# A change to a kernel

A Trainium2 kernel in raw Bass. Each change is traced through the code before it is run; then its result is given, and at the end why.

## The inputs

From the reference program:

~~~python
kernel_name = 'mk_gnn_resnorm_d2_gnn_r8_31c97c'
~~~

The reference program's inputs, by name, type and shape:

~~~text
x: float32 [12500, 64]
src: int32 [400000]
dst: int32 [400000]
edge_attr_64: float32 [400000, 64]
L0_gnn_u: float32 [16, 64]
L0_gnn_W1: float32 [128, 64]
L0_gnn_b1: float32 [64]
L0_gnn_g1: float32 [64]
L0_gnn_be1: float32 [64]
L0_gnn_W2: float32 [128, 64]
L0_gnn_b2: float32 [64]
L0_gnn_g2: float32 [64]
L0_gnn_be2: float32 [64]
L1_gnn_W: float32 [64, 64]
L1_gnn_b: float32 [64]
L1_gnn_eps: float32 []
~~~

## The kernel

This version passes the check below. Parts that the changes do not touch are left out, as marked.

~~~python
import concourse.bass as bass
from concourse import mybir
from contextlib import ExitStack
class Chain:
    def __init__(self, engine, sem, base=0):
        self.engine, self.sem, self.base, self.n = engine, sem, base, 0
    def link(self, instruction):
        self.n += 1
        instruction.then_inc(self.sem, 1)
        self.engine.wait_ge(self.sem, self.base + self.n)
def reuse(engine, sem, n):
    if not (isinstance(n, int) and n == 0):
        engine.wait_ge(sem, n)
def at(k, each, offset):
    return k * each + offset
def wait_at(engine, sem, k, each, offset):
    if not isinstance(k, int) or k * each + offset > 0:
        engine.wait_ge(sem, k * each + offset)
# ... lines 19 to 25 left out
def gnn_kernel(nc, x, src, dst, edge, W1, b1, g1, be1, W2, b2, g2, be2, W3, b3, eps1, out):
# ... lines 27 to 31 left out
    AX = mybir.AxisListType.X
    ds = bass.ds
    P = 128
    NODES, D = x.shape
    EDGES = edge.shape[0]
    EPS = 1e-5
    TG = 5
    EG = TG * P
    S = 5
    G = EDGES // EG
    SB = G // S
    WIN = 48
    NW = -(-NODES // WIN)
    HC = TG * D
    NP = 125
# ... lines 47 to 49 left out
    PT = S * CT
# ... lines 51 to 53 left out
    BODY = 4 * S
# ... lines 55 to 71 left out
    with ctx:
# ... lines 73 to 75 left out
        def sem(name):
            in_use.append(nc.alloc_semaphore(name))
            return in_use[-1]
# ... lines 79 to 87 left out
        gathered_x = [ctx.enter_context(nc.semaphore(f"gathered_x{s}")) for s in range(2 * S)]
        gathered_x1 = [ctx.enter_context(nc.semaphore(f"gathered_x1{s}")) for s in range(2 * S)]
        gathered_general = ctx.enter_context(nc.semaphore("gathered_general"))
        table = sb(ctx, "table", [P, NODES + WIN])
# ... lines 92 to 97 left out
        ident = sb(ctx, "ident", [P, P])
        halves = sb(ctx, "halves", [P, P])
        window = sb(ctx, "window", [P, WIN])
# ... lines 101 to 117 left out
        PS = ctx.enter_context(nc.psum_tensor("PS", [P, 8, 512], fp32))
# ... lines 119 to 135 left out
        def load_windows(dve, i):
            dve.load(window_regs, base_row[0:1, ds(i, 1), 0:S].rearrange("o a q -> o (a q)"))
        def windows_of_turn(dve):
            return [dve.snap(reg, min_val=0, max_val=NODES - 1) for reg in window_regs]
        def index_tiles(rows):
            return rows[:, :].bitcast(fp32).rearrange("sb (q p j) -> sb q j p", q=S, j=TG)
        def turn_indices(pe, n, q, tiles, put):
            for j in range(TG):
                to = banks(2 * (n % 2), 2, P, TG * P)[:, j * P:j * P + SB]
                last = nc.tensor.transpose(to, tiles[:, q, j, :], ident[0:SB, 0:SB])
            last.then_inc(put, 1)
# ... lines 147 to 155 left out
        with ExitStack() as here:
# ... lines 157 to 162 left out
            with ExitStack() as prep:
                src_rows = sb(prep, "src_rows", [SB, S * EG], int32)
                iota_i = sb(prep, "iota_i", [P, WIN], int32)
# ... lines 166 to 173 left out
                with nc.Block() as block:
# ... lines 175 to 191 left out
                    def _(pool):
                        nc.gpsimd.memset(ident[:, :], 0.0).then_inc(s_zero, 1)
                        pool.wait_ge(s_zero, 1)
                        nc.gpsimd.affine_select(out=ident[:, :], in_=ident[:, :], compare_op=ALU.not_equal,
# ... lines 196 to 201 left out
                        nc.gpsimd.iota(iota_i[:, :], pattern=[[1, WIN]], base=0,
# ... lines 203 to 231 left out
            RING = 2 * S
            Z = sb(here, "Z", [P, RING, TG, 2 * D])
# ... lines 234 to 241 left out
            hot = sb(here, "hot_a", [P, 5, 2, TG, WIN], bf16)
# ... lines 243 to 254 left out
            e_loaded = [sem(f"e_loaded{r}") for r in range(RING)]
            gathered = gathered_x
# ... lines 257 to 269 left out
            with nc.Block() as block:
                @block.sync
                def _(sp):
                    def body(k, slots):
                        for s in range(slots):
                            wait_at(sp, rows_done, k, BODY, s + 1 - RING)
                            sp.dma_start(Z[:, s % RING, :, D:2 * D], edge_v[at(k, BODY, s)]).then_inc(e_loaded[s % RING], 16)
# ... lines 277 to 279 left out
                def _(pool):
                    for g in range(G):
                        r = g % RING
                        if g >= RING:
                            pool.wait_ge(rows_done, g + 1 - RING)
                            carry_wait(pool)
                        for j in range(TG):
# ... lines 287 to 290 left out
                            ).then_inc(gathered[r], 16)
                @block.tensor
                def _(pe):
# ... lines 294 to 299 left out
                    for c in range(0, G, 512):
                        n = min(512, G - c)
                        last = nc.tensor.matmul(PS[:, 4 + c // 512, 0:n], ones_row[:, :],
                                                base_f[0:1, c:c + n], start=True, stop=True)
                    last.then_inc(base_put, 1)
                    pe.wait_ge(s_w, 16 * WEIGHTS)
                    nc.tensor.transpose(PS[:, 6, 0:D], W3_sb[:, :, :].rearrange("o a i -> o (a i)"),
                                        ident[0:D, 0:D]).then_inc(w3_put, 1)
# ... lines 308 to 311 left out
                    def turn_rows(k, s):
                        r = s % RING
                        wait_at(pe, zt_taken, k, BODY, s - 1)
                        pe.wait_ge(e_loaded[r], at(k, 32, 16 * (s // RING) + 16))
                        pe.wait_ge(gathered[r], at(k, 32 * TG, 16 * TG * (s // RING) + 16 * TG))
                        for j in range(TG):
                            last = nc.tensor.transpose(banks(2 * (s % 2), 2, P, EG)[:, j * P:(j + 1) * P],
                                                       Z[:, r, j, :], ident[:, :])
                        last.then_inc(rows_done, 1)
                    def dense(k, s, alone):
                        q, ab = s // 2, s % 2
                        bank = 4 + 2 * (q % 2)
                        pe.wait_ge(zt_taken, at(k, BODY, s + 1))
                        if ab == 0:
                            wait_at(pe, h_ready, k, 10, q - 1)
                        for c in range(2):
                            nc.tensor.matmul(PS[ab * D:(ab + 1) * D, bank + c, 0:HC], W1_sb[:, :],
                                             ZT[:, s % 2, c * HC:(c + 1) * HC], start=True, stop=True)
                        if alone:
                            nc.tensor.matmul(PS[D:P, bank, 0:HC], W1_sb[:, :], ZT[:, s % 2, HC:2 * HC],
                                             start=True, stop=True)
                        pe.wait_ge(hot_ready, at(k, BODY, s + 1))
                        for j in range(TG):
                            last = nc.tensor.matmul(PS[0:D, bank + ab, HC:HC + WIN], ones_bf[:, :],
                                                    hot[:, q % 5, ab, j, :], start=(j == 0), stop=(j == TG - 1))
                        last.then_inc(dense_done, 1)
# ... lines 338 to 353 left out
                def _(act):
                    def store(k, q):
                        act.wait_ge(h_ready, at(k, 10, q + 1))
                        act.dma_start(h_dram[ds(at(k, BODY, 2 * q), 2)].rearrange("g f c -> (g f) c"),
                                      h_ring[:, q % 5, :]).then_inc(h_stored[q % 5], 16)
                    def body(k, slots):
                        for s in range(slots):
                            act.wait_ge(rows_done, at(k, BODY, s + 1))
                            wait_at(act, dense_done, k, BODY, s - 1)
                            act.activation(ZT[:, s % 2, :], banks(2 * (s % 2), 2, P, EG), ACT.Copy).then_inc(zt_taken, 1)
                            if s % 2 == 1 and not (isinstance(k, int) and k == 0 and s == 1):
# ... lines 365 to 374 left out
                def _(dve):
# ... lines 376 to 394 left out
                    chain.link(nc.vector.tensor_scalar(most[:, :], most[:, :], float(WIN - 1), None, ALU.is_gt))
                    chain.link(nc.vector.tensor_scalar(least[:, :], least[:, :], 0.0, None, ALU.is_lt))
                    nc.vector.tensor_tensor(bad[:, :], most[:, :], least[:, :], ALU.add).then_inc(bad_ready, 1)
                    for c in (0, D):
                        last = nc.vector.tensor_tensor(halves[:, c:c + D], ident[:, 0:D], ident[:, D:P], ALU.add)
                    chain.link(last)
# ... lines 401 to 407 left out
                    def one_hot(k, s):
                        wait_at(dve, dense_done, k, BODY, s + 1 - 10)
                        nc.vector.tensor_tensor(
                            hot[:, s // 2 % 5, s % 2, :, :], window[:, :].unsqueeze(1).to_broadcast([P, TG, WIN]),
                            rel5[:, ds(at(k, BODY, s), 1), :].rearrange("p g t -> p (g t)").unsqueeze(2)
                            .to_broadcast([P, TG, WIN]), ALU.is_equal).then_inc(hot_ready, 1)
                    def count(k, s, firsts):
                        wait_at(dve, count_added, k, BODY, s)
                        nc.vector.tensor_tensor(table[0:D, ds(firsts[s % S], WIN)], table[0:D, ds(firsts[s % S], WIN)],
                                                PS[0:D, 4 + s % 4, HC:HC + WIN], ALU.add).then_inc(count_added, 1)
                    def pair(k, q, firsts):
                        bank = 4 + 2 * (q % 2)
                        dve.wait_ge(dense_done, at(k, BODY, 2 * q + 2))
                        for c in range(2):
                            nc.vector.bn_stats(stats[:, ds(at(k, 120, 12 * q + 6 * c), 6)],
                                               PS[:, bank + c, 0:HC]).then_inc(stats_done, 1)
                        for s in (2 * q, 2 * q + 1):
                            count(k, s, firsts[s // S])
                        wait_at(dve, h_stored[q % 5], k, 32, 16 * (q // 5))
                        nc.vector.tensor_scalar(h_ring[:, q % 5, :].rearrange("p (c e) -> p c e", c=2),
                                                PS[:, bank:bank + 2, 0:HC], b1c[:, :], None,
                                                ALU.add).then_inc(h_ready, 1)
                    def body(k, slots):
                        firsts = {}
                        for q in range(slots // 2):
                            for t in range(-(-2 * q // S), (2 * q + 1) // S + 1):
                                firsts[t] = load_pair_windows(dve, at(k, 4, t), t % 2)
                            one_hot(k, 2 * q + 2)
                            pair(k, q, firsts)
                            if 2 * q + 3 < slots or slots == BODY:
                                one_hot(k, 2 * q + 3)
                        if slots < BODY:
# ... lines 440 to 442 left out
                            nc.vector.bn_stats(stats[:, 6 * (G - 1):6 * G], PS[:, bank, 0:HC]).then_inc(stats_done, 1)
                            count(k, 2 * q, firsts[0])
                            dve.wait_ge(h_stored[q % 5], 32 * k)
                            nc.vector.tensor_scalar(h_ring[0:D, q % 5, :].rearrange("p (c e) -> p c e", c=2),
                                                    PS[0:D, bank:bank + 2, 0:HC], b1c[0:D, :], None,
                                                    ALU.add).then_inc(h_ready, 1)
                    one_hot(0, 0)
                    one_hot(0, 1)
# ... lines 451 to 458 left out
                    nc.vector.tensor_tensor(var[:, :], moments[:, 1:2], off[:, :], ALU.add).then_inc(var_in, 1)
# ... lines 460 to 464 left out
                    chain.link(nc.vector.tensor_tensor(mean[:, :], mean[:, :], b1c[:, :], ALU.add))
# ... lines 466 to 468 left out
        def pass_b(here):
            hT = sb(here, "hT", [P, 5, EG])
            mT = sb(here, "mT", [P, 5, EG])
            msg = sb(here, "msg", [P, 5, TG, 2, D])
            hot = sb(here, "hot", [P, 5, 2, TG, WIN])
# ... lines 474 to 480 left out
            added = sem("added")
# ... lines 482 to 485 left out
            with nc.Block() as block:
                @block.sync
                def _(sp):
                    def body(k, slots):
                        for q in range(slots // 2):
                            wait_at(sp, silu_done, k, 10, q + 1 - 5)
                            sp.dma_start(hT[:, q % 5, :], h_dram[ds(at(k, BODY, 2 * q), 2)].rearrange("g f c -> (g f) c")
# ... lines 493 to 497 left out
                def _(act):
                    def silu(k, q, parts):
                        act.wait_ge(h_loaded[q % 5], at(k, 32, 16 * (q // 5) + 16))
# ... lines 501 to 503 left out
                    def take(k, q, slots):
                        act.wait_ge(turned, at(k, 10, q + 1))
                        wait_at(act, summed, k, 10, q + 1 - 5)
                        act.activation(msg[:, q % 5, DVE_TILES:TG, 0:slots, :], turned_rows(q, 1)[:, :, 0:slots, :],
# ... lines 508 to 517 left out
                def _(pe):
                    def turn_rows(k, q, parts):
                        pe.wait_ge(silu_done, at(k, 10, q + 1))
                        wait_at(pe, rows_dve, k, 10, q - 1)
                        wait_at(pe, rows_act, k, 10, q - 1)
                        for j in range(TG):
                            by_act = int(j >= DVE_TILES)
                            n = j - by_act * DVE_TILES
                            last = nc.tensor.transpose(PS[:, 2 * (q % 2) + by_act, n * P:n * P + parts],
                                                       mT[0:parts, q % 5, j * P:(j + 1) * P], ident[0:parts, 0:parts])
                        last.then_inc(turned, 1)
                    def segment_sum(k, q, slots):
                        for j in range(TG):
                            last = nc.tensor.matmul(
                                PS[0:slots * D, 4 + 2 * (q % 2), 0:slots * WIN].rearrange("p (a w) -> p a w", a=slots),
                                msg[:, q % 5, j, 0:slots, :].rearrange("p a c -> p (a c)"),
                                hot[:, q % 5, 0:slots, j, :], start=(j == 0), stop=(j == TG - 1))
                        last.then_inc(summed, 1)
                    def body(k, slots):
                        for q in range(slots // 2):
                            turn_rows(k, q + 1, D if slots < BODY and q + 1 == slots // 2 else P)
                            pe.wait_ge(rows_dve, at(k, 10, q + 1))
                            pe.wait_ge(rows_act, at(k, 10, q + 1))
                            pe.wait_ge(hot_ready, at(k, 10, q + 1))
                            wait_at(pe, added, k, BODY, 2 * q - 2)
                            segment_sum(k, q, 2)
                        if slots < BODY:
# ... lines 545 to 547 left out
                            pe.wait_ge(added, 2 * PAIRS - 2)
# ... lines 549 to 552 left out
                def _(dve):
                    def one_hot(k, q, slots):
                        wait_at(dve, summed, k, 10, q + 1 - 5)
                        nc.vector.tensor_tensor(
                            hot[:, q % 5, 0:slots, :, :].rearrange("p g t w -> p (g t) w"),
                            window[:, :].unsqueeze(1).to_broadcast([P, slots * TG, WIN]),
                            rel5[:, ds(at(k, BODY, 2 * q), slots), :].rearrange("p g t -> p (g t)").unsqueeze(2)
                            .to_broadcast([P, slots * TG, WIN]), ALU.is_equal).then_inc(hot_ready, 1)
                    def take(k, q, slots):
                        dve.wait_ge(turned, at(k, 10, q + 1))
                        wait_at(dve, summed, k, 10, q + 1 - 5)
                        nc.vector.tensor_copy(msg[:, q % 5, 0:DVE_TILES, 0:slots, :],
                                              turned_rows(q, 0)[:, :, 0:slots, :]).then_inc(rows_dve, 1)
                    def add(k, s, firsts):
                        dve.wait_ge(summed, at(k, 10, s // 2 + 1))
                        wait_at(dve, added, k, BODY, s)
                        first = firsts[s // S][s % S]
                        own = PS[s % 2 * D:(s % 2 + 1) * D, 4 + s % 4 // 2 * 2, s % 2 * WIN:(s % 2 + 1) * WIN]
                        nc.vector.tensor_tensor(table[D:P, ds(first, WIN)], table[D:P, ds(first, WIN)], own,
                                                ALU.add).then_inc(added, 1)
                    def body(k, slots):
                        firsts = {} if isinstance(k, int) and k == 0 else {-1: pair_windows(dve, 1)}
                        for q in range(slots // 2):
                            one_hot(k, q + 1, 1 if slots < BODY and q + 1 == slots // 2 else 2)
                            take(k, q, 2)
                            for s in (2 * q - 2, 2 * q - 1):
                                if s >= 0 and s % S == 0:
                                    firsts[s // S] = load_pair_windows(dve, at(k, 4, s // S), s // S % 2)
                                if s >= 0 or -1 in firsts:
                                    add(k, s, firsts)
                        if slots < BODY:
                            q = slots // 2
                            take(k, q, 1)
                            for s in (2 * q - 2, 2 * q - 1, 2 * q):
                                add(k, s, firsts)
                    one_hot(0, 0, 2)
# ... lines 589 to 591 left out
        def outside(dve, chain, cur, rel, base, parts):
            one = cur[:, 1, :]
            chain.link(nc.vector.tensor_scalar(cur[:, 0, :], rel, 0.0, None, ALU.is_lt))
            chain.link(nc.vector.tensor_scalar(one, rel, float(WIN - 1), None, ALU.is_gt))
            chain.link(nc.vector.tensor_tensor(cur[:, 0, :], cur[:, 0, :], one, ALU.add))
            chain.link(nc.vector.tensor_scalar(one, rel, base, 1.0, ALU.add, ALU.add))
            chain.link(nc.vector.tensor_tensor(cur[:, 0, :], cur[:, 0, :], one, ALU.mult))
            chain.link(nc.vector.tensor_scalar(cur[:, 0, :], cur[:, 0, :], -1.0, None, ALU.add))
        with ExitStack() as here:
            h_slot = sb(here, "h_slot", [D, EG])
            silu_slot = sb(here, "silu_slot", [D, EG])
            msg = sb(here, "msg_g", [P, TG, 2 * D])
            hot = sb(here, "hot_g", [P, TG, WIN])
# ... lines 605 to 608 left out
            msg_ready = sem("gb_msg_ready")
            hot_ready = sem("gb_hot_ready")
            summed = sem("gb_summed")
            added = sem("gb_added")
# ... lines 613 to 615 left out
            with nc.Block() as block:
# ... lines 617 to 632 left out
                def _(pe):
                    with pe.If(pe.value_load(flag[0:1, 0:1], min_val=0, max_val=1) > 0):
# ... lines 635 to 637 left out
                        with pe.Fori(0, G) as g:
                            pe.wait_ge(silu_done, g + 2)
                            pe.wait_ge(msg_ready, g + 1)
                            carry_wait(pe)
                            for j in range(TG):
                                last = nc.tensor.transpose(PS[:, 2, j * D:(j + 1) * D],
                                                           silu_slot[:, j * P:(j + 1) * P], ident[0:D, 0:D])
                            last.then_inc(turned, 1)
                            pe.wait_ge(msg_ready, g + 2)
                            carry_wait(pe)
                            with pe.Fori(0, NW) as w:
                                pe.wait_ge(hot_ready, g * NW + w + 1)
                                pe.wait_ge(added, g * NW + w + 1)
                                for j in range(TG):
                                    last = nc.tensor.matmul(PS[:, 1, 0:WIN], msg[:, j, :], hot[:, j, :],
                                                            start=(j == 0), stop=(j == TG - 1))
                                last.then_inc(summed, 1)
                @block.vector
                def _(dve):
                    with dve.If(dve.value_load(flag[0:1, 0:1], min_val=0, max_val=1) > 0):
                        nc.vector.memset(msg[:, :, 0:D], 1.0).then_inc(ones_set, 1)
                        dve.sem_inc(added, 1)
                        dve.sem_inc(moved_on, 1)
                        dve.sem_inc(msg_ready, 1)
                        with dve.Fori(0, G) as g:
                            chain = Chain(dve, gb_chain, g * 6)
                            dve.wait_ge(turned, g + 2)
                            nc.vector.tensor_copy(msg[:, :, D:2 * D],
                                                  PS[:, 2, 0:HC].rearrange("p (t c) -> p t c", c=D)
                                                  ).then_inc(msg_ready, 1)
# ... lines 668 to 671 left out
                            with dve.Fori(0, NW) as w:
                                dve.wait_ge(summed, g * NW + w + 1)
                                dve.wait_ge(moved_on, g * NW + w + 1)
                                nc.vector.tensor_tensor(
                                    hot[:, :, :], window[:, :].unsqueeze(1).to_broadcast([P, TG, WIN]),
                                    cur[:, 0, :].unsqueeze(2).to_broadcast([P, TG, WIN]),
                                    ALU.is_equal).then_inc(hot_ready, 1)
                                dve.wait_ge(hot_ready, g * NW + w + 1)
                                nc.vector.tensor_scalar(cur[:, 0, :], cur[:, 0, :], -float(WIN), None,
                                                        ALU.add).then_inc(moved_on, 1)
                                dve.wait_ge(summed, g * NW + w + 2)
                                dve.wait_ge(added, g * NW + w + 1)
                                nc.vector.tensor_tensor(table[:, ds(w * WIN, WIN)], table[:, ds(w * WIN, WIN)],
                                                        PS[:, 1, 0:WIN], ALU.add).then_inc(added, 1)
# ... lines 686 to 689 left out
        def norm_vector(dve, turned, sm, square, mean, var):
# ... lines 691 to 694 left out
            def turn(i):
# ... lines 696 to 698 left out
                nc.vector.tensor_tensor(z, z, banks(0, 3, NP, PT * D).rearrange("p (t c) -> p t c", c=D),
                                        ALU.add).then_inc(sm["z_ready"], 1)
# ... lines 701 to 706 left out
                if not isinstance(i, int):
# ... lines 708 to 731 left out
        def norm_turn_back(pe, i, s, sm, act_ring, act_ready, act_turned):
# ... lines 733 to 736 left out
            for t in range(CT):
                n = s * CT + t
                last = nc.tensor.transpose(banks(0, 3, NP, PT * D)[:, n * D:(n + 1) * D],
                                           act_ring[:, s, t * NP:(t + 1) * NP], ident[0:D, 0:D])
            last.then_inc(act_turned[s], 1)
        clear_semaphores()
        with ExitStack() as here:
            QUARTER = NODES // 4
# ... lines 745 to 782 left out
            def x1_tiles(half, s, a, b):
                return x1_halves[half][:, s * CT + a:s * CT + b, :]
# ... lines 785 to 788 left out
            with nc.Block() as block:
                @block.sync
                def _(sp):
# ... lines 792 to 799 left out
                    def turn(i, half, n):
                        for s in range(S):
                            sp.wait_ge(x1_ready[s], i + 1)
                            sp.dma_start(x1_v[:, ds((i * S + s) * (CT * D), CT * D)],
                                         x1_tiles(half, s, 0, CT).rearrange("p t c -> p (t c)")
                                         ).then_inc(x1_stored[half][s], 16)
# ... lines 806 to 811 left out
                def _(pool):
# ... lines 813 to 822 left out
                    sums = table[D:P, 3 * QUARTER:NODES]
                    pool.wait_ge(shares_in[3], 16)
                    nc.gpsimd.tensor_tensor(sums, sums, shares[D:P, 3, :], ALU.mult).then_inc(last_mean_done, 1)
# ... lines 826 to 828 left out
                def _(pe):
                    def turn(i):
                        for s in range(S):
# ... lines 832 to 834 left out
                            for u in range(2):
                                last = nc.tensor.transpose(PS[:, s, u * NP:(u + 1) * NP],
                                                           x_ring[:, s, 2 * u:2 * u + 2, :].rearrange("p t c -> p (t c)"),
                                                           ident[0:NP, 0:NP])
                            last.then_inc(x_turned[s], 1)
# ... lines 840 to 846 left out
                    def turn(i):
                        for s in range(S):
                            if not isinstance(i, int):
# ... lines 850 to 864 left out
                    def turn(i, half, n):
                        for s in range(S):
# ... lines 867 to 869 left out
                            for u in range(2):
                                last = nc.tensor.transpose(PS[:, s, u * NP:(u + 1) * NP],
                                                           x1_tiles(half, s, 2 * u, 2 * u + 2)
                                                           .rearrange("p t c -> p (t c)"), ident[0:NP, 0:NP])
                            last.then_inc(x1_turned[s], 1)
# ... lines 875 to 884 left out
                                act.activation(x_rows(i, s, odd), x_put(s, odd), ACT.Copy).then_inc(xT_ready[s], 1)
                    turn(0)
                    with act.Fori(1, PIECES) as i:
                        turn(i)
                    def turn(i):
                        for s in range(S):
                            act.wait_ge(h2_put, i * S + s + 1)
                            carry_wait(act)
                            act.activation(table_t[0:D, ds((i * S + s) * CT, CT), :],
                                           PS[0:D, s, 0:CN].rearrange("f (t p) -> f t p", t=CT),
                                           ACT.Identity, bias=b2c[:, :]).then_inc(h2_ready, 1)
                    turn(0)
                    with act.Fori(1, PIECES) as i:
                        turn(i)
                    act.wait_ge(var2_in, 1)
                    act.activation(root[:, :], moments[:, 1:2], ACT.Sqrt, bias=epsP[0:D, :]).then_inc(root2, 1)
                    act.wait_ge(bn2_ready, 1)
                    def silu(i):
                        for s in range(S):
                            reuse(act, act_turned[s], i)
                            carry_wait(act)
                            act.activation(act_ring[:, s, :].rearrange("f (t p) -> f t p", t=CT),
                                           table_t[0:D, ds((i * S + s) * CT, CT), :], ACT.Silu,
                                           bias=shift2[:, :], scale=scale2[:, :]).then_inc(act_ready[s], 1)
                    norm_act(act, norm_n, square, var_z, silu)
                    def turn(i):
                        for s in range(S):
                            act.wait_ge(x1_turned[s], i + 1)
                            carry_wait(act)
                            for odd in range(1 if s in ODD_BY_DVE else 2):
                                act.activation(x_rows(i, s, odd), x_put(s, odd), ACT.Identity,
                                               scale=eps1c[odd * D:(odd + 1) * D, :]).then_inc(x1T_ready[s], 1)
                    turn(0)
                    with act.Fori(1, PIECES) as i:
                        turn(i)
                @block.vector
                def _(dve):
                    chain = Chain(dve, count_chain)
                    nc.vector.tensor_scalar(eps1c[:, :], eps_c[:, :], 1.0, None, ALU.add)
                    dve.wait_ge(counts_in, 16)
                    chain.link(nc.vector.tensor_scalar(counts[:, :], counts[:, :], 1.0, None, ALU.max))
                    nc.vector.reciprocal(counts[:, :], counts[:, :]).then_inc(shares_made, 1)
                    for n in range(3):
                        sums = table[D:P, n * QUARTER:(n + 1) * QUARTER]
                        dve.wait_ge(shares_in[n], 16)
                        nc.vector.tensor_tensor(sums, sums, shares[D:P, n, :], ALU.mult).then_inc(means_done, 1)
                    def turn(i):
                        for s in range(S):
                            k = i * S + s
                            dve.wait_ge(h2_ready, k + 1)
                            nc.vector.bn_stats(stats[:, ds(k * 6, 6)], table_t[0:D, ds(k * CT, CT), :]
                                               ).then_inc(h2_stats, 1)
                    turn(0)
                    with dve.Fori(1, PIECES) as i:
                        turn(i)
                    dve.wait_ge(h2_stats, CHUNKS)
                    nc.vector.bn_aggr(moments[:, :], stats[:, :]).then_inc(var2_in, 1)
                    dve.wait_ge(root2, 1)
                    chain = Chain(dve, n_chain)
                    chain.link(nc.vector.reciprocal(root[:, :], root[:, :]))
                    chain.link(nc.vector.tensor_tensor(scale2[:, :], root[:, :], g2c[:, :], ALU.mult))
                    chain.link(nc.vector.tensor_tensor(root[:, :], moments[:, 0:1], scale2[:, :], ALU.mult))
                    nc.vector.tensor_tensor(shift2[:, :], be2c[:, :], root[:, :], ALU.subtract).then_inc(bn2_ready, 1)
                    norm_vector(dve, act_turned, norm_n, square, mean_z, var_z)
                    def turn(i, half, n):
                        for s in range(S):
                            tiles = ds((i * S + s) * CT, CT)
                            if not isinstance(i, int) or i >= 2:
                                dve.wait_ge(x1_turned[s], i - 1)
                                dve.wait_ge(x1_stored[half][s], n * 16)
                            nc.vector.tensor_tensor(x1_tiles(half, s, 0, CT), x3[:, tiles, :],
                                                    var_z[:, tiles].unsqueeze(2).to_broadcast([NP, CT, D]),
                                                    ALU.mult).then_inc(x1_ready[s], 1)
                            if s - 2 in ODD_BY_DVE:
                                dve.wait_ge(x1_turned[s - 2], i + 1)
                                nc.vector.tensor_scalar(x_rows(i, s - 2, 1), x_put(s - 2, 1), eps1c[D:P, :], None,
                                                        ALU.mult).then_inc(x1T_ready[s - 2], 1)
                    turn(0, 0, 0)
                    turn(1, 1, 0)
                    loop_halves(dve, 2, PIECES, turn)
# ... lines 965 to 989 stand in the diff
                            load(k, s)
                            if isinstance(k, int) and k == 0 and s == RING - 1:
                                sp.dma_start(x_nodes[:, :], x1_v).then_inc(x1_kept, 16)
                    all_bodies(sp, body)
                    sp.wait_ge(x1_kept, 16)
                @block.gpsimd
                def _(pool):
# ... lines 997 to 1003 stand in the diff
                            nc.gpsimd.indirect_dma_start(
                                out=X[:, r, j, :], out_offset=None, in_=x1_dram,
                                in_offset=bass.IndirectOffsetOnAxis(ap=src_idx[:, n:n + 1], axis=0)
# ... lines 1007 to 1044 stand in the diff
                def _(dve):
                    def one_hot(k, s):
                        wait_at(dve, summed, k, BODY, s + 1 - RING)
                        nc.vector.tensor_tensor(
# ... lines 1049 to 1069 stand in the diff
            X = sb(here, "X_g", [P, TG, D])
            msg = sb(here, "msg_h", [P, TG, D])
            hot = sb(here, "hot_h", [P, TG, WIN])
            cur = sb(here, "cur_h", [P, 2, TG])
            e_in = sem("gc_e_in")
            idx_in = sem("gc_idx_in")
            rows_in = gathered_general
            sum_in = sem("gc_sum_in")
            msg_ready = sem("gc_msg_ready")
            hot_ready = sem("gc_hot_ready")
            summed = sem("gc_summed")
            added = sem("gc_added")
            moved_on = sem("gc_moved_on")
            gc_chain = sem("gc_chain")
            with nc.Block() as block:
                @block.sync
                def _(sp):
                    with sp.If(sp.value_load(flag[0:1, 0:1], min_val=0, max_val=1) > 0):
                        with sp.Fori(0, G) as g:
                            sp.wait_ge(msg_ready, g + 1)
                            sp.dma_start(E[:, :, :], edge_v[g]).then_inc(e_in, 16)
                @block.gpsimd
                def _(pool):
                    with pool.If(pool.value_load(flag[0:1, 0:1], min_val=0, max_val=1) > 0):
                        with pool.Fori(0, G) as g:
                            pool.wait_ge(idx_in, g + 1)
                            carry_wait(pool)
                            for j in range(TG):
                                nc.gpsimd.indirect_dma_start(
                                    out=X[:, j, :], out_offset=None, in_=x1_dram,
                                    in_offset=bass.IndirectOffsetOnAxis(ap=idx_ring[:, 0, j:j + 1], axis=0)
                                ).then_inc(rows_in, 16)
                @block.scalar
                def _(act):
                    with act.If(act.value_load(flag[0:1, 0:1], min_val=0, max_val=1) > 0):
                        act.sem_inc(msg_ready, 1)
                        with act.Fori(0, G) as g:
                            act.wait_ge(sum_in, g + 1)
                            act.wait_ge(added, g * NW + 1)
                            act.activation(msg[:, :, :], E[:, :, :], ACT.Relu).then_inc(msg_ready, 1)
                @block.tensor
                def _(pe):
                    with pe.If(pe.value_load(flag[0:1, 0:1], min_val=0, max_val=1) > 0):
                        pe.sem_inc(summed, 1)
                        with pe.Fori(0, G) as g:
                            pe.wait_ge(msg_ready, g + 2)
                            carry_wait(pe)
                            with pe.Fori(0, NW) as w:
                                pe.wait_ge(hot_ready, g * NW + w + 1)
                                pe.wait_ge(added, g * NW + w + 1)
                                for j in range(TG):
                                    last = nc.tensor.matmul(PS[D:P, 1, 0:WIN], msg[:, j, :], hot[:, j, :],
                                                            start=(j == 0), stop=(j == TG - 1))
                                last.then_inc(summed, 1)
                @block.vector
                def _(dve):
                    with dve.If(dve.value_load(flag[0:1, 0:1], min_val=0, max_val=1) > 0):
                        dve.sem_inc(added, 1)
                        dve.sem_inc(moved_on, 1)
                        with dve.Fori(0, G) as g:
                            nc.vector.tensor_copy(idx_ring[:, 0, :], src_idx[:, ds(g * TG, TG)]).then_inc(idx_in, 1)
                            dve.wait_ge(e_in, g * 16 + 16)
                            dve.wait_ge(rows_in, g * (16 * TG) + 16 * TG)
                            nc.vector.tensor_tensor(E[:, :, :], X[:, :, :], E[:, :, :], ALU.add).then_inc(sum_in, 1)
                            chain = Chain(dve, gc_chain, g * 6)
                            dve.wait_ge(moved_on, g * NW + 1)
                            outside(dve, chain, cur, rel5[:, ds(g, 1), :].rearrange("p a t -> p (a t)"),
                                    base_all[:, ds(g, 1)], P)
                            carry_wait(dve)
                            with dve.Fori(0, NW) as w:
                                dve.wait_ge(summed, g * NW + w + 1)
                                dve.wait_ge(moved_on, g * NW + w + 1)
                                nc.vector.tensor_tensor(
                                    hot[:, :, :], window[:, :].unsqueeze(1).to_broadcast([P, TG, WIN]),
                                    cur[:, 0, :].unsqueeze(2).to_broadcast([P, TG, WIN]),
                                    ALU.is_equal).then_inc(hot_ready, 1)
                                dve.wait_ge(hot_ready, g * NW + w + 1)
                                nc.vector.tensor_scalar(cur[:, 0, :], cur[:, 0, :], -float(WIN), None,
                                                        ALU.add).then_inc(moved_on, 1)
                                dve.wait_ge(summed, g * NW + w + 2)
                                dve.wait_ge(added, g * NW + w + 1)
                                nc.vector.tensor_tensor(table[D:P, ds(w * WIN, WIN)], table[D:P, ds(w * WIN, WIN)],
                                                        PS[D:P, 1, 0:WIN], ALU.add).then_inc(added, 1)
# ... lines 1153 to 1233 left out
~~~

## The check

Each version is built for the chip and then run in the instruction-level simulator with its race detector on. The run must end, and the outputs must be finite and agree with the reference within bounds. A version can fail by a data race, a semaphore race, a deadlock, NaN or inf, wrong values, a read of memory that it has not written, or a refusal by the build. The simulator fills memory that was never written with NaN and refuses most reads of bytes that still belong to an earlier tile. The race detector takes semaphore waits and drains, with what follows from them, as order. Queue order serves between TensorE's matmuls and transposes, except in the row-tile case below; on another engine it does not order a compute instruction's write after an earlier compute instruction's read, whatever the distance. It also counts as data races, when nothing orders them, two engines on one PSUM bank and 32-partition quadrant, reads included; two matmuls from different row tiles of one tiling mode into one bank and quadrant; and two Pool instructions in which different Q7 cores both read or both write the same 16 partitions, the cores being counted from each operand's start partition. A wait on an engine's compute instruction covers its earlier compute instructions. Most reads of SBUF or PSUM bytes last written under another tensor's name are refused, padding included.

## Change 1, to the kernel above

~~~diff
--- before.py
+++ after.py
@@ -965,25 +965,27 @@
         clear_semaphores()
         with ExitStack() as here:
             RING = 2 * S
+            SUMS = 2 * S
             E = sb(here, "E", [P, RING, TG, D])
             X = sb(here, "X", [P, RING, TG, D])
-            AHEAD = 3
-            SUMS = 4
             msg = sb(here, "msg_c", [P, RING, TG, D])
             hot = sb(here, "hot_c", [P, RING, TG, WIN])
             e_loaded = [sem(f"c_e_loaded{r}") for r in range(RING)]
             gathered = gathered_x1
-            sum_put = sem("sum_put")
+            rows_added = sem("rows_added")
             hot_ready = sem("c_hot_ready")
             msg_ready = sem("c_msg_ready")
             summed = sem("c_summed")
             added = sem("c_added")
             x1_kept = sem("x1_kept")
+            def sums(s):
+                half = s // S % 2 * D
+                return PS[half:half + D, s % S, 0:WIN]
             with nc.Block() as block:
                 @block.sync
                 def _(sp):
                     def load(k, s):
-                        wait_at(sp, sum_put, k, BODY, s + 1 - RING)
+                        wait_at(sp, msg_ready, k, BODY, s + 1 - RING)
                         sp.dma_start(E[:, s % RING, :, :], edge_v[at(k, BODY, s)]).then_inc(e_loaded[s % RING], 16)
                     def body(k, slots):
                         for s in range(slots):
@@ -997,7 +999,7 @@
                     for g in range(G):
                         r = g % RING
                         if g >= RING:
-                            pool.wait_ge(sum_put, g + 1 - RING)
+                            pool.wait_ge(rows_added, g + 1 - RING)
                             carry_wait(pool)
                         for j in range(TG):
                             n = g * TG + j
@@ -1007,38 +1009,25 @@
                             ).then_inc(gathered[r], 16)
                 @block.tensor
                 def _(pe):
-                    def edge_sum(k, s):
-                        r = s % RING
-                        wait_at(pe, msg_ready, k, BODY, s + 1 - SUMS)
-                        pe.wait_ge(e_loaded[r], at(k, 32, 16 * (s // RING) + 16))
-                        nc.tensor.matmul(PS[:, s % SUMS, 0:HC], ident[:, :], E[:, r, :, :].rearrange("p t c -> p (t c)"),
-                                         start=True, stop=False)
-                        pe.wait_ge(gathered[r], at(k, 32 * TG, 16 * TG * (s // RING) + 16 * TG))
-                        nc.tensor.matmul(PS[:, s % SUMS, 0:HC], ident[:, :], X[:, r, :, :].rearrange("p t c -> p (t c)"),
-                                         start=False, stop=True).then_inc(sum_put, 1)
                     def segment_sum(k, s):
                         pe.wait_ge(hot_ready, at(k, BODY, s + 1))
                         pe.wait_ge(msg_ready, at(k, BODY, s + 1))
                         wait_at(pe, added, k, BODY, s + 1 - SUMS)
                         for j in range(TG):
-                            last = nc.tensor.matmul(PS[D:P, SUMS + s % SUMS, 0:WIN], msg[:, s % RING, j, :], hot[:, s % RING, j, :],
+                            last = nc.tensor.matmul(sums(s), msg[:, s % RING, j, :], hot[:, s % RING, j, :],
                                                     start=(j == 0), stop=(j == TG - 1))
                         last.then_inc(summed, 1)
                     def body(k, slots):
                         for s in range(slots):
-                            if not (slots < BODY and s + AHEAD >= slots):
-                                edge_sum(k, s + AHEAD)
                             segment_sum(k, s)
-                    for s in range(AHEAD):
-                        edge_sum(0, s)
                     all_bodies(pe, body)
                 @block.scalar
                 def _(act):
                     def body(k, slots):
                         for s in range(slots):
-                            act.wait_ge(sum_put, at(k, BODY, s + 1))
+                            act.wait_ge(rows_added, at(k, BODY, s + 1))
                             wait_at(act, summed, k, BODY, s + 1 - RING)
-                            act.activation(msg[:, s % RING, :, :].rearrange("p t c -> p (t c)"), PS[:, s % SUMS, 0:HC],
+                            act.activation(msg[:, s % RING, :, :], E[:, s % RING, :, :],
                                            ACT.Relu).then_inc(msg_ready, 1)
                     all_bodies(act, body)
                 @block.vector
@@ -1049,21 +1038,31 @@
                             hot[:, s % RING, :, :], window[:, :].unsqueeze(1).to_broadcast([P, TG, WIN]),
                             rel5[:, ds(at(k, BODY, s), 1), :].rearrange("p a t -> p (a t)").unsqueeze(2)
                             .to_broadcast([P, TG, WIN]), ALU.is_equal).then_inc(hot_ready, 1)
+                    def add_rows(k, s):
+                        r = s % RING
+                        dve.wait_ge(e_loaded[r], at(k, 32, 16 * (s // RING) + 16))
+                        dve.wait_ge(gathered[r], at(k, 32 * TG, 16 * TG * (s // RING) + 16 * TG))
+                        nc.vector.tensor_tensor(E[:, r, :, :], X[:, r, :, :], E[:, r, :, :],
+                                                ALU.add).then_inc(rows_added, 1)
                     def add(k, s, first):
                         dve.wait_ge(summed, at(k, BODY, s + 1))
                         wait_at(dve, added, k, BODY, s)
                         nc.vector.tensor_tensor(table[D:P, ds(first, WIN)], table[D:P, ds(first, WIN)],
-                                                PS[D:P, SUMS + s % SUMS, 0:WIN], ALU.add).then_inc(added, 1)
+                                                sums(s), ALU.add).then_inc(added, 1)
                     def body(k, slots):
                         for s in range(slots):
-                            if s % S == 0:
-                                load_windows(dve, at(k, 4, s // S))
+                            if s % S == 0 and not (isinstance(k, int) and k == 0 and s == 0):
+                                load_windows(dve, at(k, 4, s // S - 1))
                                 firsts = windows_of_turn(dve)
-                            if not (slots < BODY and s + AHEAD >= slots):
-                                one_hot(k, s + AHEAD)
-                            add(k, s, firsts[s % S])
-                    for s in range(AHEAD):
-                        one_hot(0, s)
+                            one_hot(k, s)
+                            add_rows(k, s)
+                            if s >= S or not (isinstance(k, int) and k == 0):
+                                add(k, s - S, firsts[s % S])
+                        if slots < BODY:
+                            load_windows(dve, at(k, 4, 0))
+                            firsts = windows_of_turn(dve)
+                            for s in range(slots):
+                                add(k, s, firsts[s])
                     all_bodies(dve, body)
         with ExitStack() as here:
             E = sb(here, "E_g", [P, TG, D])
~~~

### Trace

1. The hunks, in order.
   - Setup: `SUMS` goes from 4 to 2*S = 10. `AHEAD` and `sum_put` go, `rows_added` comes, and `sums(s)` picks `PS[half:half+D, s % S, 0:WIN]`.
   - SP: the load of `E` waits on `msg_ready` instead of `sum_put`.
   - Pool: the gather into `X` waits on `rows_added`.
   - PE: `edge_sum` goes, and the segment sum writes `sums(s)`.
   - ACT: Relu reads SBUF `E` instead of PSUM, after `rows_added`.
   - DVE: `add_rows` writes E = X + E, `add` reads `sums(s)`, and adds trail by S = 5 slots with a tail flush.

2. Geometry. `ident[:, 0:D]` with `ident[:, D:P]` gives D = 64. Slots 0..4 take banks 0..4 on partitions 0-63, slots 5..9 take banks 0..4 on 64-127, and slot 10 returns to bank 0, low half. BODY = 20 is a multiple of 10, so slot k*20+s has the same place as s. For s = -5, -5//5 = -1, modulo 2 is 1, so half = 64, bank 0; true slot 15 has 15//5 = 3, also half 64, bank 0. For s = -1, bank 4, high half, matches slot 19.

3. Can PE write a bank and half that DVE reads? PE at slot s has waited `added` >= s-9, so the read of slot s-10 is complete. Slots s-9 to s-1 may still be read, and none shares both bank and half with s. Slot s-5 shares the bank only: partitions 0-63 against 64-127, different quadrants. The Trainium skill's PSUM page states that accesses in different quadrants of one bank run clean. The test `wait_at(pe, added, k, BODY, s + 1 - SUMS)` closes this.

4. Does `start=True` for one half damage the other half's unread sum? The PSUM page limits the clearing to bits of the quadrants written, leaving data alone. A 64-column output touches two quadrants. All matmuls contract over 128 partitions, so there are no separate row tiles. No damage.

5. Legality. `msg[:, r, j, :]` is [128, 64], `hot[:, r, j, :]` is [128, 48], and the output is [64, 48] at partition 0 or 64, 192 bytes in a bank. In `add`, the SBUF input `table[D:P]` and the output start at 64, while the PSUM input starts at 0 or 64. Pass B reads `own` at `s % 2 * D` against `table[D:P]`, the same mix. Only one input is in PSUM. `add_rows` has both SBUF inputs at partition 0, with equal [128, 5, 64] shapes. ACT reads and writes the same shape.

6. The ring `E`. The load of slot 10 waits `msg_ready` >= 1, meaning that ACT has read E slot 0. ACT itself waited `rows_added` >= 1, so the DVE read and write of that slot are earlier as well. In `add_rows` for s = 10, k = 0, the wait is `e_loaded[0]` >= 32, two loads of 16. For k = 1, s = 0 it is 32+16 = 48, the third load. Each slot has its own semaphore, and its next load starts only after the former was consumed, so partial counts cannot mix.

7. The ring `X`. The gather for g = 10 waits `rows_added` >= 1, its only reader. `gathered[r]` is awaited at 80 for the first use, 160 for the second and 240 at k = 1, s = 0: five gathers of 16 each time. The in-place add reads and writes element for element in one instruction.

8. The removed waits. `edge_sum` held waits on `msg_ready`, `e_loaded` and `gathered`. The first guarded PSUM sums that no longer exist; the other two now stand in `add_rows`. `msg` is overwritten after `summed` >= s-9, and `hot` after the same count. PE waits both `hot_ready` and `msg_ready` at s+1. Nothing is left unguarded.

9. DVE against itself. Queue order is not enough there. `table` is read and written by each `add`, and overlapping windows matter. Slot 0 has no prior add. Slot 1 waits `added` >= 1. At k = 1, s = 0, `add(k, -5)` waits `summed` >= 16 and `added` >= 15; exactly 15 adds (0..14) came before. `E[r]` rewritten by DVE ten slots later is ordered through ACT, SP and the load's semaphore.

10. Windows. In body 0, s = 0..4 add nothing. At s = 5 the load is turn 5//5-1 = 0, and adds 0..4 use `firsts[0..4]`. At s = 15 it is turn 2, adds 10..14. At k = 1, s = 0 it is turn 4-1 = 3, adds 15..19, and at s = 5 turn 4, adds 20..24. Does 4k-1 go negative? Only when k = 0, which the `isinstance` test excludes for s = 0. `all_bodies` is left out, so how the range of k is carried is not visible; waits with negative constants already form such expressions.

11. The tail. Does the flush fit five registers? `firsts[s]` needs slots <= 5. Pass A's tail, `count(k, 2 * q, firsts[0])` with `q = slots // 2`, makes slots odd and places them all in one turn, consistent with 5. The loop then adds the last five slots of the prior body under turn 4k-1, and the flush loads turn 4k and adds tail slots 0..4. Every slot is added once.

12. Deadlock? DVE at s = 5 waits `summed` >= 1. PE needs `hot_ready` 1 and `msg_ready` 1, and ACT needs `rows_added` 1; DVE did both at s = 0. Is the lag of 5 too long for the depth of 10? At s = 10, `one_hot` needs `summed` >= 1, already had. PE at 10 needs `added` >= 1, done at DVE s = 5. SP at 10 needs `msg_ready` 1. In the tail, PE's last slot t needs `added` >= t-9, while DVE has added through t-5. No cycle appears.

13. Semaphores and names. `rows_added` has one incrementer, DVE, and replaces `sum_put` one for one. `sums` in the earlier Pool and DVE functions is their own local. ACT's read of `E` finds bytes written under `E` by the load and by DVE. No buffer grows.

14. Weighing. No fault was found. The riskiest new access is DVE reading one half of a bank while PE fills the other, closed by `half = s // S % 2 * D` with the `added` wait at depth 10. The remaining doubt is the left-out `all_bodies` and the 4k-1 address. The forecast is a pass.

Verdict before the run: it passes the check (chance of passing: 88 in 100).

### Result

The version passed the check. It also gave the right result on a Trainium2 chip.

## Why change 1 passed

A near version failed with a data race:

~~~text
PsumBankConflict: PSUM bank conflict (core 0): PE WRITE(PS) and the earlier DVE READ(PS) both use PSUM bank 0, partitions 64-95, and nothing orders them: the earlier instruction is DVE instruction #3599 and engine PE is only synchronized with DVE instructions through #3598.
Prior Instruction I-27718 : DVE TensorTensor out=[dt.float32@table_set:R[DVE_tmp_27723][[12548, 64], [1, 48]]] in=[dt.float32@table_set:R[DVE_tmp_27723][[12548, 64], [1, 48]], dt.float32@PS_set+262144:[[4096, 64], [1, 48]]] op=AluOpType.add  update:S[c_added]++1
[cut]
~~~

From that version to this one:

~~~diff
--- before.py
+++ after.py
@@ -980,6 +980,6 @@
             x1_kept = sem("x1_kept")
             def sums(s):
-                side = s // S % 2 * WIN
-                return PS[D:P, s % S, side:side + WIN]
+                half = s // S % 2 * D
+                return PS[half:half + D, s % S, 0:WIN]
             with nc.Block() as block:
                 @block.sync
~~~

The place most open to failure is PE filling a PSUM bank that DVE is still reading. `add(k, s - S, firsts[s % S])` runs straight after `add_rows(k, s)`. PE at slot s waits `msg_ready` for s+1, which through ACT and `rows_added` orders it after `add_rows` of slot s, so after the adds up to s-6. Nothing orders it after the add of s-5, which reads the same bank `s % S`; the `added` wait asks only for s-9 adds. `half = s // S % 2 * D` puts those two slots on partitions 0-63 and 64-127, in different quadrants. The PSUM page states that different quadrants of one bank may be accessed together. That rule decides the case.

The near version kept every slot on `PS[D:P, ...]` and changed only the columns by `side`. Its message shows exactly this pair of engines: bank 0, partitions 64-95, with DVE #3599 unordered and PE synchronized through #3598. The instruction is the `add`, since it updates `c_added`. #3598 is likely `add_rows`, and the PE write likely belongs to the slot five later. Disjoint columns do not help, because the rule goes by bank and quadrant.

The trace in hindsight. Step 3 decided it: it singled out slot s-5 as sharing only the bank. Its "Slots s-9 to s-1 may still be read" is false: the waits on `msg_ready` and `rows_added` already order the adds through s-6, so only s-5 to s-1 are open. Also, the `added` wait does not close the s-5 pair; the partition half does.

Step 11 reached 5 tail slots from oddness and `firsts[0]`, which also allow 3; `src_rows`, shaped `[SB, S * EG]` with `SB = G // S`, covers every edge only if G is a multiple of 5, and that fixes it at 5. Steps 10 and 11 rested on the left-out `all_bodies`. The pass settles the tail and the `4k-1` window address for this input.

To carry over. When adds are made to trail a PSUM ring, find the newest read that the producer's waits cover, and check that every later read that nothing orders against the new write differs from it in bank or 32-partition quadrant, not merely in columns.
